# Start-up path: split first-weight load, PE warm-up, activation-table preloads, and per-block softplus and dt·u for blocks 0 and 1 of the first chunk

A Trainium2 kernel in raw Bass, reviewed for correctness before it was run.

## The reference

~~~python
import numpy as np
import jax
import jax.numpy as jnp
def _softmax(x, axis=-1):
    return jax.nn.softmax(x, axis=axis)
def _gelu(x):
    return jax.nn.gelu(x, approximate=True)
def _silu(x):
    return jax.nn.silu(x)
def _sigmoid(x):
    return jax.nn.sigmoid(x)
def _layernorm(x, axis=-1, eps=1e-05):
    m = jnp.mean(x, axis=axis, keepdims=True)
    v = jnp.var(x, axis=axis, keepdims=True)
    return (x - m) / jnp.sqrt(v + eps)
def _scatter_add(tgt, idx, src, axis=0):
    return tgt.at[idx].add(src)
def _segment_sum(src, seg, n):
    return jax.ops.segment_sum(src, seg, n)
kernel_name = 'mk_seq_postln_d1_jaxref_r4_10acc4'
def setup_inputs(seed: int=0):
    np.random.seed(seed)
    _w = jnp.asarray
    def _L0_attn_setup():
        import jax, jax.numpy as jnp
        import numpy as np
        D_MODEL = 256
        D_STATE = 16
        D_CONV = 4
        EXPAND = 2
        D_INNER = EXPAND * D_MODEL
        DT_RANK = D_MODEL // 16
        BATCH = 4
        SEQ = 512
        key = jax.random.key(seed)
        ks = jax.random.split(key, 9)
        s = lambda k, shape, sc: jax.random.normal(k, shape, jnp.float32) * sc
        x = s(ks[0], (BATCH, SEQ, D_MODEL), 1.0)
        W_in = s(ks[1], (2 * D_INNER, D_MODEL), D_MODEL ** (-0.5))
        conv_w = s(ks[2], (D_INNER, D_CONV), D_CONV ** (-0.5))
        conv_b = s(ks[3], (D_INNER,), 0.02)
        W_xproj = s(ks[4], (DT_RANK + 2 * D_STATE, D_INNER), D_INNER ** (-0.5))
        W_dt = s(ks[5], (D_INNER, DT_RANK), DT_RANK ** (-0.5))
        b_dt = jax.random.uniform(ks[6], (D_INNER,), jnp.float32, -4.0, -1.0)
        A_log = jnp.log(jnp.tile(jnp.arange(1, D_STATE + 1, dtype=jnp.float32), (D_INNER, 1)))
        D_skip = jnp.ones((D_INNER,), jnp.float32)
        W_out = s(ks[7], (D_MODEL, D_INNER), D_INNER ** (-0.5))
        return dict(x=x, W_in=W_in, conv_w=conv_w, conv_b=conv_b, W_xproj=W_xproj, W_dt=W_dt, b_dt=b_dt, A_log=A_log, D_skip=D_skip, W_out=W_out)
    _L0_attn_in = _L0_attn_setup()
    def _L0_ffn_setup():
        import jax, jax.numpy as jnp
        import numpy as np
        DIM = 256
        HIDDEN = 768
        SCALE = 1.0 / 127.0
        def _dequant(w_int, dtype):
            return w_int.astype(dtype) * jnp.asarray(SCALE, dtype)
        key = jax.random.key(seed)
        k_x, k_g, k_u, k_d = jax.random.split(key, 4)
        x = jax.random.normal(k_x, (4, 512, DIM), dtype=jnp.float32)
        w_gate = jax.random.randint(k_g, (HIDDEN, DIM), -127, 128, dtype=jnp.int32)
        w_up = jax.random.randint(k_u, (HIDDEN, DIM), -127, 128, dtype=jnp.int32)
        w_down = jax.random.randint(k_d, (DIM, HIDDEN), -127, 128, dtype=jnp.int32)
        return {'x': x, 'w_gate': w_gate, 'w_up': w_up, 'w_down': w_down}
    _L0_ffn_in = _L0_ffn_setup()
    _d = {'L0_attn_x': _L0_attn_in['x'], 'L0_attn_W_in': _L0_attn_in['W_in'], 'L0_attn_conv_w': _L0_attn_in['conv_w'], 'L0_attn_conv_b': _L0_attn_in['conv_b'], 'L0_attn_W_xproj': _L0_attn_in['W_xproj'], 'L0_attn_W_dt': _L0_attn_in['W_dt'], 'L0_attn_b_dt': _L0_attn_in['b_dt'], 'L0_attn_A_log': _L0_attn_in['A_log'], 'L0_attn_D_skip': _L0_attn_in['D_skip'], 'L0_attn_W_out': _L0_attn_in['W_out'], 'L0_ffn_w_gate': _L0_ffn_in['w_gate'], 'L0_ffn_w_up': _L0_ffn_in['w_up'], 'L0_ffn_w_down': _L0_ffn_in['w_down']}
    _x0 = _d['L0_attn_x']
    _d['L0_attn_x'] = jax.random.normal(jax.random.fold_in(jax.random.key(seed), 1), (8, 1024, 256), dtype=_x0.dtype)
    del _x0
    return _d
def reference(L0_attn_x, L0_attn_W_in, L0_attn_conv_w, L0_attn_conv_b, L0_attn_W_xproj, L0_attn_W_dt, L0_attn_b_dt, L0_attn_A_log, L0_attn_D_skip, L0_attn_W_out, L0_ffn_w_gate, L0_ffn_w_up, L0_ffn_w_down):
    def _L0_attn_ref(x, W_in, conv_w, conv_b, W_xproj, W_dt, b_dt, A_log, D_skip, W_out):
        import jax, jax.numpy as jnp
        import numpy as np
        D_MODEL = 256
        D_STATE = 16
        D_CONV = 4
        EXPAND = 2
        D_INNER = EXPAND * D_MODEL
        DT_RANK = D_MODEL // 16
        BATCH = 4
        SEQ = 512
        silu = jax.nn.silu
        xz = jnp.einsum('bld,ed->ble', x, W_in)
        xi, z = jnp.split(xz, 2, axis=-1)
        K = conv_w.shape[1]
        L = xi.shape[1]
        xpad = jnp.pad(xi, ((0, 0), (K - 1, 0), (0, 0)))
        xc = sum((xpad[:, k:k + L, :] * conv_w[:, k] for k in range(K)))
        u = silu(xc + conv_b)
        dbl = jnp.einsum('blc,ec->ble', u, W_xproj)
        dt = jax.nn.softplus(jnp.einsum('blr,cr->blc', dbl[..., :DT_RANK], W_dt) + b_dt)
        Bs = dbl[..., DT_RANK:DT_RANK + D_STATE]
        Cs = dbl[..., DT_RANK + D_STATE:]
        A = -jnp.exp(A_log)
        def step(h, inp):
            dt_t, B_t, C_t, u_t = inp
            dA = jnp.exp(dt_t[:, :, None] * A)
            h = h * dA + (dt_t * u_t)[:, :, None] * B_t[:, None, :]
            y = jnp.einsum('bcs,bs->bc', h, C_t)
            return (h, y)
        h0 = jnp.zeros((x.shape[0], D_INNER, D_STATE), x.dtype)
        xs = (jnp.swapaxes(dt, 0, 1), jnp.swapaxes(Bs, 0, 1), jnp.swapaxes(Cs, 0, 1), jnp.swapaxes(u, 0, 1))
        _, ys = jax.lax.scan(step, h0, xs)
        y = jnp.swapaxes(ys, 0, 1) + u * D_skip
        y = y * silu(z)
        return jnp.einsum('blc,dc->bld', y, W_out)
    def _L0_ffn_ref(x, w_gate, w_up, w_down):
        import jax, jax.numpy as jnp
        import numpy as np
        DIM = 256
        HIDDEN = 768
        SCALE = 1.0 / 127.0
        def _dequant(w_int, dtype):
            return w_int.astype(dtype) * jnp.asarray(SCALE, dtype)
        wg = _dequant(w_gate, x.dtype)
        wu = _dequant(w_up, x.dtype)
        wd = _dequant(w_down, x.dtype)
        gate = jnp.einsum('bsd,hd->bsh', x, wg)
        up = jnp.einsum('bsd,hd->bsh', x, wu)
        h = jax.nn.silu(gate) * up
        return jnp.einsum('bsh,dh->bsd', h, wd)
    x = L0_attn_x
    x = _layernorm(x + _L0_attn_ref(x, L0_attn_W_in, L0_attn_conv_w, L0_attn_conv_b, L0_attn_W_xproj, L0_attn_W_dt, L0_attn_b_dt, L0_attn_A_log, L0_attn_D_skip, L0_attn_W_out), axis=-1)
    x = _layernorm(x + _L0_ffn_ref(x, L0_ffn_w_gate, L0_ffn_w_up, L0_ffn_w_down), axis=-1)
    return x
_drawn_inputs = setup_inputs
def setup_inputs(seed=0):
    import zlib
    import numpy as np
    out = dict(_drawn_inputs(seed))
    spreads = {'L0_attn_D_skip': (1.0, 0.2)}
    factors = {'L0_attn_conv_b': 4.852}
    for name, (base, spread) in spreads.items():
        noise = np.random.default_rng([zlib.crc32(name.encode()), seed]).standard_normal(out[name].shape)
        drawn = base * np.exp(spread * noise) if base else spread * noise
        out[name] = jnp.asarray(drawn.astype(out[name].dtype))
    for name, factor in factors.items():
        out[name] = (out[name] * factor).astype(out[name].dtype)
    return out
~~~

## The kernel before

This version passed the check below.

Parts that the change does not touch are left out, as marked.

~~~python
from contextlib import ExitStack
import concourse.bass as bass
from concourse import mybir
P = 128
T = 512
TB = T // P
TS = 32
HTS = 8
DECAYS = 3
HS = 3
DM = 256
DI = 512
CB = DI // P
N = 16
R = 16
KW = 4
HD = 768
HB = HD // P
DH = DM // P
EPS = 1e-5
QUADS = CB * N // 4
LAPS = -(-QUADS // HS)
STEPS = CB * N
EXP_LN_SET = "natural_log_exp_and_others"
ALU = mybir.AluOpType
ACT = mybir.ActivationFunctionType
F32 = mybir.dt.float32
I32 = mybir.dt.int32
PE_SIDE = {
    (0, 1): [("sum", 14)], (0, 2): [("xi", 0)], (0, 3): [("xi", 1)], (1, 1): [("xi", 2)], (1, 2): [("sum", 15)],
    (1, 3): [("z", 0)], (2, 1): [("xi", 3), ("turn", 3)], (2, 3): [("sum", 0), ("z", 1), ("out", 0)],
    (3, 1): [("sum", 1)], (3, 3): [("z", 2)], (4, 1): [("z", 3)], (4, 2): [("out", 1)], (4, 3): [("sum", 2)],
    (5, 1): [("xproj", 0), ("sum", 3)], (5, 3): [("turn", 0)], (6, 1): [("sum", 4)],
    (6, 2): [("x1T", 0), ("x1T", 1)], (6, 3): [("dt", 0)], (7, 1): [("sum", 5)], (7, 2): [("dt", 1)],
    (7, 3): [("gate", 0)], (8, 1): [("sum", 6), ("dt", 2), ("dt", 3)], (8, 2): [("gate", 1)],
    (8, 3): [("gate", 2), ("up", 0)], (9, 0): [("up", 1)], (9, 1): [("sum", 7)], (9, 3): [("up", 2)],
    (10, 1): [("gate", 3), ("turn", 1), ("sum", 8)], (10, 3): [("gate", 4)], (11, 1): [("up", 3)],
    (11, 3): [("up", 4)], (12, 1): [("sum", 9), ("sum", 10)], (12, 3): [("gate", 5)], (13, 1): [("up", 5)],
    (13, 3): [("sum", 11)], (14, 1): [("turn", 2)], (14, 2): [("down", 0)], (15, 0): [("sum", 12)],
    (15, 1): [("down", 1)], (15, 3): [("sum", 13)],
}
ACT_SIDE = {
    (0, 0): [("hT", 60), ("log", 1)], (0, 1): [("hT", 61)], (0, 2): [("xi", 0), ("hT", 62), ("hT", 63)],
    (0, 3): [("xi", 1), ("hT", 0), ("hT", 1)], (1, 0): [("xi", 2)], (1, 2): [("hT", 2), ("hT", 3)],
    (2, 0): [("z", 0), ("y", 3), ("hT", 4), ("hT", 5)], (2, 1): [("xi", 3)], (2, 3): [("norm", 1)],
    (3, 1): [("hT", 6)], (3, 2): [("hT", 7), ("z", 1)], (4, 0): [("hT", 8), ("hT", 9)],
    (4, 1): [("hT", 10), ("hT", 11)],
    (4, 3): [("z", 2), ("hT", 12), ("u", 0), ("sz", 0), ("sz", 1), ("z", 3), ("sz", 2), ("hT", 13), ("hT", 14), ("u", 1), ("sz", 3), ("u", 2), ("u", 3), ("hT", 15)],
    (5, 0): [("hT", 16)], (5, 1): [("hT", 17)], (5, 2): [("xproj", 0), ("y", 0), ("hT", 18)],
    (6, 0): [("hT", 19), ("hT", 20), ("norm", 0)], (6, 1): [("hT", 21), ("x1T", 0), ("hT", 22), ("hT", 23)],
    (6, 2): [("x1T", 1), ("hT", 24)], (7, 0): [("hT", 25), ("bias", 0)],
    (7, 1): [("bias", 1), ("hT", 26), ("hT", 27)], (7, 3): [("tanh", 0), ("hT", 28), ("bias", 2)],
    (8, 0): [("hT", 29)], (8, 1): [("bias", 3), ("hT", 30), ("tanh", 1), ("hT", 31)], (8, 3): [("tanh", 2)],
    (9, 2): [("hT", 32), ("hT", 33)], (9, 3): [("hT", 34)], (10, 0): [("hT", 35), ("y", 1)],
    (10, 1): [("hT", 36)], (10, 3): [("hT", 37), ("tanh", 3), ("hT", 38)], (11, 1): [("hT", 39)],
    (11, 2): [("hT", 40), ("hT", 41), ("tanh", 4)], (11, 3): [("hT", 42)], (12, 0): [("hT", 43)],
# ... lines 57 to 61 left out
DVE_SIDE = {
# ... lines 63 to 71 left out
POOL_SIDE = {
# ... lines 73 to 76 left out
RING = 2
DENSE = [
# ... lines 79 to 83 left out
HEAD = ("xi", "xproj", "dt")
TAIL = ("out", "x1T", "gate", "up", "down")
class Chunk:
# ... lines 87 to 95 left out
    def tokens(self):
        return self.row * (2 * T) + self.half * T
def wait(eng, sem, value):
    if not isinstance(value, int) or value > 0:
        eng.wait_ge(sem, value)
def decay_slot(parity, i):
    return (i + parity * (STEPS % DECAYS)) % DECAYS
# ... lines 103 to 135 left out
def mamba_ffn(nc, x, xT, W_inT, conv_w, conv_b, W_xT, W_dtT, b_dt, A_log, D_skip, W_outT,
              w_gT, w_uT, w_dT, out):
    ROWS = x.shape[0] // (2 * T)
    bc_dram = nc.dram_tensor("bc_scratch", [2 * N, T], F32, kind="Internal").ap()
    with ExitStack() as ctx:
        def sb(name, shape, dt=F32):
            return ctx.enter_context(nc.sbuf_tensor(name, shape, dt))
        def pb(name):
            return ctx.enter_context(nc.psum_tensor(name, [P, 512], F32))
        def sem(name):
            return ctx.enter_context(nc.semaphore(name))
# ... lines 147 to 186 left out
        shift = sb("shift", [P, 2, TB])
        spare_g = sb("spare_g", [P, TB])
        tp = [pb(f"tp{i}") for i in range(2)]
        yb = pb("yb")
        ring = [pb(f"ring{i}") for i in range(RING)]
        decay = [pb(f"decay{i}") for i in range(DECAYS)]
        def hidden_block(m):
            return xi[:, m, KW - 1:] if m < CB else hid[:, m - CB, :]
        def bank(what, i):
            return ring[ring_slot(what, i)]
        l_in = sem("l_in"); l_cv = sem("l_cv"); l_w = sem("l_w"); l_xt = [sem("l_xt0"), sem("l_xt1")]; l_res = sem("l_res")
        st_bc = sem("st_bc"); l_c = sem("l_c"); l_b = [sem(f"l_b{g}") for g in range(4)]
        st_out = sem("st_out")
        p_t = sem("p_t"); p_y = sem("p_y"); p_xi = sem("p_xi"); p_z = sem("p_z"); p_x = sem("p_x")
        p_dt = sem("p_dt"); p_turn = sem("p_turn"); p_out = sem("p_out"); p_x1T = sem("p_x1T")
        p_gate = sem("p_gate"); p_up = sem("p_up"); p_down = sem("p_down")
        a_da = sem("a_da"); a_ev = sem("a_ev"); a_xi = sem("a_xi"); a_u = sem("a_u"); a_z = sem("a_z")
        a_sz = sem("a_sz"); a_xb = sem("a_xb"); a_dbl = sem("a_dbl"); a_e = sem("a_e"); a_ln = sem("a_ln")
        a_y = sem("a_y"); a_x1T = sem("a_x1T"); a_th = sem("a_th"); a_x1 = sem("a_x1"); a_o = sem("a_o"); a_set = sem("a_set")
        v_h = sem("v_h"); v_y = sem("v_y"); v_conv = sem("v_conv"); v_mn = sem("v_mn"); v_dt = sem("v_dt")
        v_r1 = sem("v_r1"); v_s1 = sem("v_s1"); v_gs = sem("v_gs")
        v_hid = sem("v_hid"); v_r2 = sem("v_r2"); v_s2 = sem("v_s2"); v_set = sem("v_set")
        g_set = sem("g_set"); g_zero = sem("g_zero"); g_dr = sem("g_dr"); g_dc = sem("g_dc"); g_y = sem("g_y")
        g_head = sem("g_head"); g_dtu = sem("g_dtu")
        g_n = [sem("g_n1"), sem("g_n2")]
        conv_loads = [
            (cw[:, :, :], conv_w.rearrange("(a p) n -> p a n", p=P)),
            (cbias[:, :], conv_b),
        ]
        loads = [
            (w_x[:, :, :], W_xT.rearrange("(a p) n -> p a n", p=P)),
            (w_dt[0:R, :], W_dtT),
            (bdt[:, :], b_dt),
            (a_neg[:, :, :], A_log.rearrange("(a p) n -> p a n", p=P)),
            (dsk[:, :], D_skip),
            (w_out[:, :, :], W_outT.rearrange("(a p) n -> p a n", p=P)),
            (w_g[:, :, :].bitcast(I32), w_gT.rearrange("(a p) n -> p a n", p=P)),
            (w_u[:, :, :].bitcast(I32), w_uT.rearrange("(a p) n -> p a n", p=P)),
            (w_d[:, :, :].bitcast(I32), w_dT.rearrange("(a p) n -> p a n", p=P)),
        ]
        ALL_LOADED = 16 * (1 + len(loads))
        SETUP_V = 4
        block = ctx.enter_context(nc.Block())
        @block.sync
        def _(eng):
            def load_xt(k):
                eng.dma_start(xt[:, k.parity, :, :],
                              xT[:, bass.ds(k.tokens(), T)].rearrange("(a p) t -> p a t", p=P))\
                   .then_inc(l_xt[k.parity], 16)
            def spread_bc(k, b_first=False):
                wait(eng, a_dbl, k.count(2, 2))
                eng.dma_start(bc_dram, dbl[R:R + 2 * N, :]).then_inc(st_bc, 16)
# ... lines 239 to 242 left out
                for n in range(N):
                    g, s = n // 4, n % 4
                    eng.dma_start(c_col[s:P - 3 + s:4, g, :], bc_dram[N + n, :].rearrange("(b t) -> t b", t=TS),
                                  allow_slow_non_contiguous=True).then_inc(l_c, 16)
            def load_b(g):
                src = bc_dram[4 * g:4 * g + 4, :].rearrange("(o n) t -> o n t", o=1)
# ... lines 249 to 254 left out
            def load_res(k):
                wait(eng, st_out, k.count(16, 0))
                eng.dma_start(res[:, :, :],
                              x[bass.ds(k.tokens(), T), :].rearrange("(a p) d -> p a d", p=P))\
                   .then_inc(l_res, 16)
            def chunk(k, tail, head, more, late=True):
                if late:
                    store(k + -2)
                if tail:
                    load_res(k + -1)
                if head:
                    spread_bc(k + 1)
                if more:
                    if tail:
                        wait(eng, p_up, k.count(6, 0))
                    else:
                        wait(eng, p_z, k.count(4, 4))
                    load_xt(k + 2)
                if head:
                    for g in range(4):
                        wait(eng, g_dr, k.count(32, 24 + 2 * g + 2))
                        load_b(g)
            load_xt(Chunk(0, 0))
            for half in (slice(0, DI), slice(DI, 2 * DI)):
                eng.dma_start(w_in[:, :, half], W_inT[:, half].rearrange("(a p) n -> p a n", p=P))\
                   .then_inc(l_in if half.start == 0 else l_w, 16)
                if half.start == 0:
                    for dst, src in conv_loads:
                        eng.dma_start(dst, src).then_inc(l_cv, 16)
            eng.wait_ge(g_zero, 2)
            for dst, src in loads:
                eng.dma_start(dst, src).then_inc(l_w, 16)
            load_xt(Chunk(0, 1))
            spread_bc(Chunk(0, 0), b_first=True)
            for half in range(2):
                chunk(Chunk(0, half), half == 1, True, True, False)
            with eng.Fori(1, ROWS - 1) as row:
                for half in range(2):
                    chunk(Chunk(row, half), True, True, True)
            for half in range(2):
                chunk(Chunk(ROWS - 1, half), True, half == 0, False)
            kl = Chunk(ROWS - 1, 1)
            store(kl + -1)
            load_res(kl)
            store(kl)
            eng.wait_ge(st_out, 2 * ROWS * 16)
        @block.gpsimd
        def _(eng):
            tt = nc.gpsimd.tensor_tensor
            def drive_unit(k, j):
                cb, n = j // 8, 2 * (j % 8)
                wait(eng, v_h, k.count(STEPS, 2 * (j - 4) + 2))
                if cb == 0 and n % 4 == 0:
                    wait(eng, l_b[n // 4], k.count(16, 16))
                if j % 16 == 0:
                    wait(eng, g_dtu, k.count(2, j // 16 + 1))
                src = dtu[:, cb, :].rearrange("p (o t) -> p o t", o=1).to_broadcast([P, 2, T])
                tt(drive[:, j % 4, :, :], src, b_all[:, n:n + 2, :], ALU.mult).then_inc(g_dr, 1)
            def diagonals(k, g):
                if g == 0:
                    wait(eng, l_c, k.count(16 * N, 16 * N))
                wait(eng, p_y, k.count(64, -64 + 4 * (12 + g) + 4))
                mask = of_token[:, :].rearrange("p (o t) -> p o t", o=1).to_broadcast([P, N, TS])
                col = c_col[:, g, :].rearrange("p (b o) -> p b o", o=1).to_broadcast([P, N, TS])
                tt(diag_c[:, g, :, :], mask, col, ALU.mult).then_inc(g_dc, 1)
            def gate_y(k, cb):
                wait(eng, v_y, k.count(4, cb + 1))
                wait(eng, a_sz, k.count(4, cb + 1))
                tt(yg[:, cb, :], yg[:, cb, :], sz[:, cb, :], ALU.mult).then_inc(g_y, 1)
            def heads(k):
                wait(eng, v_conv, k.count(12, 0))
                tt(spare_g[:, :], eps[:, :], minus[:, :], ALU.mult)
                if k.parity:
                    nc.gpsimd.tensor_copy(xi[:, :, 0:KW - 1], xi[:, :, T:T + KW - 1]).then_inc(g_head, 1)
                else:
                    nc.gpsimd.memset(xi[:, :, 0:KW - 1], 0.0).then_inc(g_head, 1)
            def dt_times_u(k, half):
                two = slice(2 * half, 2 * half + 2)
                wait(eng, v_dt, k.count(2, half + 1))
                wait(eng, g_dr, k.count(32, -32 + 16 * (half + 1)))
                tt(dtu[:, two, :], dt[:, two, :], u[:, k.parity, two, :], ALU.mult).then_inc(g_dtu, 1)
            def scale_and_shift(k, norm):
                wait(eng, (v_s1, v_s2)[norm], k.count(8, 8))
                wait(eng, (a_x1, a_o)[norm], k.count(4, 0))
                tt(var[:, norm, :], mv[:, norm, :, 1], eps[:, :], ALU.add).then_inc(g_n[norm], 1)
                tt(shift[:, norm, :], mv[:, norm, :, 0], minus[:, :], ALU.mult).then_inc(g_n[norm], 1)
                eng.wait_ge(g_n[norm], k.count(4, 1))
                tt(rstd[:, norm, :], var[:, norm, :], half_neg[:, :], ALU.pow).then_inc(g_n[norm], 1)
                eng.wait_ge(g_n[norm], k.count(4, 3))
                tt(shift[:, norm, :], shift[:, norm, :], rstd[:, norm, :], ALU.mult).then_inc(g_n[norm], 1)
            def side(k, q, j, tail, head, late, first):
                for what, i in POOL_SIDE.get((q, j), []):
                    if what == "gate":
                        if i < CB - 1:
                            gate_y(k, i)
                        elif not first:
                            gate_y(k + -1, i)
                    if what == "std" and (late if i else tail):
                        scale_and_shift(k + (-2 if i else -1), i)
                    if what == "diag" and i == 0 and head:
                        diagonals(k + 1, 0)
                    if what == "diag" and i > 0 and not first:
                        diagonals(k, i)
                    if what == "heads" and head:
                        heads(k + 2)
                    if what == "dtu":
                        if i == 0 and head:
                            dt_times_u(k + 1, 0)
                        if i == 1:
                            dt_times_u(k, 1)
            def chunk(k, tail, head, late=True, first=False):
                side(k, 0, -1, tail, head, late, first)
                for q in range(QUADS):
                    for j in range(2):
                        drive_unit(k, 2 * q + j)
                        side(k, q, j, tail, head, late, first)
                        if first and q in (1, 2):
                            diagonals(k, 2 * q + j - 2)
            nc.gpsimd.memset(w_dt[:, :], 0.0).then_inc(g_zero, 1)
            nc.gpsimd.memset(dbl[:, :], 0.0).then_inc(g_zero, 1)
            nc.gpsimd.memset(ident[:, :], 0.0).then_inc(g_set, 1)
            nc.gpsimd.memset(half_neg[:, :], -0.5).then_inc(g_set, 1)
            nc.gpsimd.memset(eps[:, :], EPS).then_inc(g_set, 1)
            nc.gpsimd.memset(minus[:, :], -1.0).then_inc(g_set, 1)
            nc.gpsimd.memset(of_token[:, :], 1.0).then_inc(g_set, 1)
            eng.wait_ge(g_set, 5)
            nc.gpsimd.affine_select(out=ident[:, :], in_=ident[:, :], compare_op=ALU.not_equal, fill=1.0,
                                    base=0, pattern=[[-1, P]], channel_multiplier=1).then_inc(g_set, 1)
            eng.wait_ge(g_set, 6)
            for base, sign in ((0, 1), (3, -1)):
                nc.gpsimd.affine_select(out=of_token[:, :], in_=of_token[:, :], compare_op=ALU.is_ge,
                                        fill=0.0, base=base, pattern=[[-4 * sign, TS]],
                                        channel_multiplier=sign).then_inc(g_set, 1)
                eng.wait_ge(g_set, 7 if sign > 0 else 8)
            k0 = Chunk(0, 0)
            heads(k0)
            heads(k0 + 1)
            dt_times_u(k0, 0)
            for half in range(2):
                chunk(Chunk(0, half), half == 1, True, False, half == 0)
            with eng.Fori(1, ROWS - 1) as row:
                for half in range(2):
                    chunk(Chunk(row, half), True, True)
            for half in range(2):
                chunk(Chunk(ROWS - 1, half), True, half == 0)
            kl = Chunk(ROWS - 1, 1)
            scale_and_shift(kl + -1, 1)
            gate_y(kl, CB - 1)
            scale_and_shift(kl, 0)
            scale_and_shift(kl, 1)
        @block.scalar
        def _(eng):
            act = nc.scalar.activation
            def decay_step(k, i):
                cb, n = i // N, i % N
                wait(eng, v_h, k.count(STEPS, decay_before(k.parity, i) + 1))
                if i % 32 == 0:
                    wait(eng, v_dt, k.count(2, i // 32 + 1))
                act(decay[decay_slot(k.parity, i)][:, :], dt[:, cb, :], ACT.Exp,
                    scale=a_neg[:, cb, n:n + 1]).then_inc(a_da, 1)
            def evacuate(k, g):
                wait(eng, p_t, k.count(64, g + 1))
                wait(eng, p_y, k.count(64, g - HTS + 1))
                act(hT[:, g % HTS, :], tp[g % 2][:, :], ACT.Copy).then_inc(a_ev, 1)
            def copy_xi(k, cb):
                wait(eng, p_xi, k.count(4, cb + 1))
                wait(eng, g_head, k.count(1, 1))
                wait(eng, v_dt, k.count(2, -1 + cb // 2))
                if cb == 0:
                    wait(eng, p_down, k.count(2, -4))
                act(acc[:, cb, :], bank("xi", cb)[:, :], ACT.Identity, scale=cw[:, cb, KW - 1:KW],
                    bias=cbias[:, cb:cb + 1]).then_inc(a_xi, 1)
                act(xi[:, cb, KW - 1:], bank("xi", cb)[:, :], ACT.Copy).then_inc(a_xi, 1)
            def copy_z(k, cb):
                wait(eng, p_z, k.count(4, cb + 1))
                wait(eng, g_y, k.count(4, cb - 3))
                act(sz[:, cb, :], bank("z", cb)[:, :], ACT.Copy).then_inc(a_z, 1)
            def copy_y(k, cb):
                wait(eng, p_y, k.count(64, 16 * (cb + 1)))
                wait(eng, p_turn, k.count(4, cb))
                act(yt[:, :], yb[:, :], ACT.Copy).then_inc(a_y, 1)
            def silu_u(k, cb):
                wait(eng, v_conv, k.count(12, 3 * (cb + 1)))
                wait(eng, v_y, k.count(4, -4))
                act(u[:, k.parity, cb, :], acc[:, cb, :], ACT.Silu).then_inc(a_u, 1)
            def silu_z(k, cb):
                eng.wait_ge(a_z, k.count(4, cb + 1))
                act(sz[:, cb, :], sz[:, cb, :], ACT.Silu).then_inc(a_sz, 1)
            def copy_dbl(k):
                wait(eng, p_x, k.count(1, 1))
                wait(eng, st_bc, k.count(16, 0))
                for b in range(2):
                    act(dbl[0:R + 2 * N, b * T // 2:(b + 1) * T // 2], bank("xproj", 0)[b * P // 2:b * P // 2 + R + 2 * N, 0:T // 2],
                        ACT.Copy).then_inc(a_dbl, 1)
            def add_bias(k, cb):
                wait(eng, p_dt, k.count(4, cb + 1))
                act(acc[:, cb, :], bank("dt", cb)[:, :], ACT.Identity, bias=bdt[:, cb:cb + 1]).then_inc(a_xb, 1)
            def softplus_log(k, half):
                two = dt[:, 2 * half:2 * half + 2, :]
                wait(eng, v_mn, k.count(2, half + 1))
                act(two, two, ACT.Exp).then_inc(a_e, 1)
                eng.wait_ge(a_e, k.count(2, half + 1))
                act(two, two, ACT.Ln, bias=1.0).then_inc(a_ln, 1)
            def copy_x1T(k, dh):
                wait(eng, p_x1T, k.count(2, dh + 1))
                act(xt[:, (k.parity + 1) % 2, dh, :], bank("x1T", dh)[:, :], ACT.Copy).then_inc(a_x1T, 1)
            def normalise(k, norm, done):
                wait(eng, g_n[norm], k.count(4, 4))
                for tb in range(TB):
                    act(res[:, tb, :], res[:, tb, :], ACT.Identity, scale=rstd[:, norm, tb:tb + 1],
                        bias=shift[:, norm, tb:tb + 1]).then_inc(done, 1)
            def tanh_gate(k, m, more):
                wait(eng, p_gate, k.count(6, m + 1))
                if m == 0 and more:
                    wait(eng, g_head, (k + 3).count(1, 1))
                act(hidden_block(m), bank("gate", m)[:, :], ACT.Tanh, scale=0.5).then_inc(a_th, 1)
            def side(k, q, j, tail, head, late, first):
                for what, i in ACT_SIDE.get((q, j), []):
                    if what == "hT":
# ... lines 474 to 483 left out
                    if what == "sz":
                        silu_z(k, i)
                    if what == "xproj" and head:
                        copy_dbl(k + 1)
                    if what == "bias" and head:
                        add_bias(k + 1, i)
                    if what == "log" and i == 0 and head:
                        nc.scalar.preload_act_table_set(EXP_LN_SET)
                        softplus_log(k + 1, 0)
                    if what == "log" and i == 1:
                        softplus_log(k, 1)
                    if what == "y":
                        if i < CB - 1:
                            copy_y(k, i)
                        elif not first:
                            copy_y(k + -1, i)
                    if what == "norm" and (late if i else tail):
                        normalise(k + (-2 if i else -1), i, (a_x1, a_o)[i])
                    if what == "x1T" and tail:
                        copy_x1T(k + -1, i)
                    if what == "tanh" and tail:
                        tanh_gate(k + -1, i, head)
            def chunk(k, tail, head, late=True, first=False):
                side(k, 0, -1, tail, head, late, first)
                for q in range(QUADS):
                    for j in range(4):
                        i = 4 * q + 2 + j
                        if i < STEPS:
                            decay_step(k, i)
                        elif head:
                            decay_step(k + 1, i - STEPS)
                        side(k, q, j, tail, head, late, first)
            k0 = Chunk(0, 0)
            eng.wait_ge(l_cv, 16 * len(conv_loads))
            for cb in range(CB):
                copy_xi(k0, cb)
            for cb in range(CB):
                silu_u(k0, cb)
            copy_dbl(k0)
            nc.scalar.preload_act_table_set(EXP_LN_SET)
            eng.wait_ge(l_w, ALL_LOADED)
            act(a_neg[:, :, :], a_neg[:, :, :], ACT.Exp).then_inc(a_set, 1)
            for cb in range(CB):
                add_bias(k0, cb)
            softplus_log(k0, 0)
            eng.wait_ge(v_set, SETUP_V)
            decay_step(k0, 0)
            decay_step(k0, 1)
            for half in range(2):
                chunk(Chunk(0, half), half == 1, True, False, half == 0)
            with eng.Fori(1, ROWS - 1) as row:
                for half in range(2):
                    chunk(Chunk(row, half), True, True)
            for half in range(2):
                chunk(Chunk(ROWS - 1, half), True, half == 0)
            kl = Chunk(ROWS - 1, 1)
            for g in range(60, 64):
                evacuate(kl, g)
            copy_y(kl, CB - 1)
            normalise(kl + -1, 1, a_o)
            normalise(kl, 0, a_x1)
            for dh in range(DH):
                copy_x1T(kl, dh)
            for m in range(HB):
                tanh_gate(kl, m, False)
            normalise(kl, 1, a_o)
        @block.vector
        def _(eng):
            tt, ts, stt = nc.vector.tensor_tensor, nc.vector.tensor_scalar, nc.vector.scalar_tensor_tensor
            def scan(k, i):
                q = i // 4
# ... lines 555 to 569 left out
            def add_skip(k, cb):
# ... lines 571 to 574 left out
                stt(yg[:, cb, :], u[:, k.parity, cb, :], dsk[:, cb:cb + 1], bank("turn", cb)[:, :], ALU.mult, ALU.add)\
                    .then_inc(v_y, 1)
            def conv(k, cb, part):
                if part == 0:
                    wait(eng, a_xi, k.count(8, 2 * cb + 2))
                for tap in ((2,), (1, 0))[part]:
                    if tap < 2:
                        eng.wait_ge(v_conv, k.count(12, 3 * cb + 2 - tap))
                    stt(acc[:, cb, :], xi[:, cb, tap:tap + T], cw[:, cb, tap:tap + 1], acc[:, cb, :],
                        ALU.mult, ALU.add).then_inc(v_conv, 1)
            def clamp(k, half):
                two = slice(2 * half, 2 * half + 2)
                wait(eng, a_xb, k.count(4, 2 * half + 2))
                wait(eng, a_da, k.count(STEPS, -STEPS + 32 * (half + 1)))
                ts(dt[:, two, :], acc[:, two, :], 40.0, None, ALU.min).then_inc(v_mn, 1)
            def softplus_max(k, half):
                two = slice(2 * half, 2 * half + 2)
                wait(eng, a_ln, k.count(2, half + 1))
                tt(dt[:, two, :], acc[:, two, :], dt[:, two, :], ALU.max).then_inc(v_dt, 1)
            def add_and_stats(k, i, norm, ready, what, done, stat):
                wait(eng, ready, k.count(2, i + 1))
                if norm == 0 and i == 0:
                    wait(eng, l_res, k.count(16, 16))
                two = res[:, 2 * i:2 * i + 2, :]
                tt(two, bank(what, i)[:, :].rearrange("p (a d) -> p a d", a=2), two, ALU.add).then_inc(done, 1)
                eng.wait_ge(done, k.count(2, i + 1))
                for tb in (2 * i, 2 * i + 1):
                    nc.vector.bn_stats(stats[:, norm, tb, :], res[:, tb, :]).then_inc(stat, 1)
# ... lines 603 to 606 left out
            def gate_silu(k, m):
                wait(eng, a_th, k.count(6, m + 1))
                stt(hidden_block(m), hidden_block(m), 1.0, bank("gate", m)[:, :], ALU.add, ALU.mult).then_inc(v_gs, 1)
            def hidden(k, m):
                wait(eng, p_up, k.count(6, m + 1))
                eng.wait_ge(v_gs, k.count(6, m + 1))
                tt(hidden_block(m), bank("up", m)[:, :], hidden_block(m), ALU.mult).then_inc(v_hid, 1)
            def rest_of_layer(k, what, i):
                if what == "r1":
# ... lines 616 to 620 left out
                if what == "r2":
                    add_and_stats(k, i, 1, p_down, "down", v_r2, v_s2)
            def side(k, q, j, tail, head, first):
                for what, i, *part in DVE_SIDE.get((q, j), []):
                    if what == "clamp":
# ... lines 626 to 629 left out
                    if what == "max":
                        if i == 1:
                            softplus_max(k, 1)
                        elif head:
                            softplus_max(k + 1, 0)
                    if what == "conv" and head:
                        conv(k + 1, i, part[0])
                    if what == "skip":
                        if i < CB - 1:
                            add_skip(k, i)
                        elif not first:
                            add_skip(k + -1, i)
                    if tail:
                        rest_of_layer(k + -1, what, i)
            def chunk(k, tail, head, first=False):
                side(k, 0, -1, tail, head, first)
                for q in range(QUADS):
                    for j in range(4):
                        scan(k, 4 * q + j)
                        side(k, q, j, tail, head, first)
            k0 = Chunk(0, 0)
            eng.wait_ge(l_cv, 16 * len(conv_loads))
            for cb in range(CB):
                conv(k0, cb, 0)
                conv(k0, cb, 1)
            eng.wait_ge(l_w, ALL_LOADED)
            for w, s in ((w_g, 1.0 / 127.0), (w_u, 1.0 / 127.0)):
                ts(w[:, :, :], w[:, :, :].bitcast(I32), s, None, ALU.mult).then_inc(v_set, 1)
            ts(w_d[:, :, :], w_d[:, :, :].bitcast(I32), 1.0 / 127.0, 0.5, ALU.mult, ALU.mult)\
                .then_inc(v_set, 1)
            eng.wait_ge(a_set, 1)
            ts(a_neg[:, :, :], a_neg[:, :, :], -1.0, None, ALU.mult).then_inc(v_set, 1)
            clamp(k0, 0)
            softplus_max(k0, 0)
            for half in range(2):
                chunk(Chunk(0, half), half == 1, True, half == 0)
            with eng.Fori(1, ROWS - 1) as row:
                for half in range(2):
                    chunk(Chunk(row, half), True, True)
            for half in range(2):
                chunk(Chunk(ROWS - 1, half), True, half == 0)
            kl = Chunk(ROWS - 1, 1)
            add_skip(kl, CB - 1)
            for at in sorted(DVE_SIDE):
                for what, i, *part in DVE_SIDE[at]:
                    rest_of_layer(kl, what, i)
        @block.tensor
        def _(eng):
            mm = nc.tensor.matmul
            def transposes(k, g):
                q, f = g // 4, g % 4
# ... lines 681 to 683 left out
                for b in range(4):
                    t0 = h_offset(k.parity, q) + (4 * f + b) * TS
                    last = nc.tensor.transpose(tp[g % 2][:, b * P:(b + 1) * P],
                                               h[:, h_slot(k.parity, q), t0:t0 + TS, :].rearrange("p t s -> p (t s)"),
                                               ident[:, :])
                last.then_inc(p_t, 1)
            def sum_states(k, g):
# ... lines 691 to 700 left out
                last.then_inc(p_y, 1)
            def product(bank, pairs, done):
                for i, (lhsT, rhs) in enumerate(pairs):
                    last = mm(bank, lhsT, rhs, start=i == 0, stop=i == len(pairs) - 1)
                last.then_inc(done, 1)
            def left(k, what, n):
                evacuated = {
# ... lines 708 to 759 left out
            def turn_x1(k, dh):
# ... lines 761 to 764 left out
                last.then_inc(p_x1T, 1)
            def gate_up(k, m, weight, to, done):
                if m == 0:
                    wait(eng, a_x1T, k.count(2, 2))
# ... lines 769 to 802 left out
            def side(k, q, j, kind, kind_of_previous):
                for what, i in PE_SIDE.get((q, j), []):
                    if what == "sum":
                        of = k if i < QUADS - 2 else k + -1
                        if of is k or kind != "first":
                            for g in range(4 * i, 4 * i + 4):
                                sum_states(of, g)
                    elif in_chunk((what, i), kind):
                        room(k, what, i, kind, kind_of_previous)
                        dense(k, what, i)
            def chunk(k, kind, kind_of_previous):
                side(k, 0, -1, kind, kind_of_previous)
                for q in range(QUADS):
                    for j in range(4):
                        if q >= 1:
                            transposes(k, 4 * (q - 1) + j)
                        elif kind != "first":
                            transposes(k + -1, 4 * (QUADS - 1) + j)
                        side(k, q, j, kind, kind_of_previous)
            eng.wait_ge(l_in, 16)
            before = Chunk(0, 0) + -1
            in_ring = {}
            for what, i in [item for item in DENSE if item[0] in HEAD]:
                if what == "xproj":
                    eng.wait_ge(l_w, ALL_LOADED)
                slot = ring_slot(what, i)
                if slot in in_ring:
                    left(before, *in_ring[slot])
                dense(before, what, i)
                in_ring[slot] = (what, i)
            for what, i in in_ring.values():
                left(before, what, i)
            eng.wait_ge(g_set, 6)
            eng.wait_ge(v_set, SETUP_V)
            chunk(Chunk(0, 0), "first", None)
            chunk(Chunk(0, 1), "steady", "first")
            with eng.Fori(1, ROWS - 1) as row:
                for half in range(2):
                    chunk(Chunk(row, half), "steady", "steady")
# ... lines 842 to 852 left out
def kernel(L0_attn_x, L0_attn_W_in, L0_attn_conv_w, L0_attn_conv_b, L0_attn_W_xproj, L0_attn_W_dt,
# ... lines 854 to 869 left out
    args = [nc.dram_tensor(k, v.shape, mybir.dt.from_np(v.dtype), kind="ExternalInput").ap()
            for k, v in arrays.items()]
    out = nc.dram_tensor("out", x.shape, F32, kind="ExternalOutput").ap()
# ... lines 873 to 876 left out
~~~

## The change

The change shortens the prologue before the first scan step. The first 128 columns of `w_in` get their own DMA so that the `xi` 0 product can start early. The PE is warmed with zero matmuls while the loads run, and activation tables are preloaded ahead of use. For blocks 0 and 1 of the first chunk, softplus and dt·u run one channel block at a time, with the product moved to the vector engine under new `f_*` semaphores, so decay and drive can begin once block 0 is ready. The steady-state counters keep their old values through one stand-in increment of `g_dtu`.

~~~diff
--- before.py
+++ after.py
@@ -21,8 +21,9 @@
 QUADS = CB * N // 4
 LAPS = -(-QUADS // HS)
 STEPS = CB * N
 EXP_LN_SET = "natural_log_exp_and_others"
+SILU_SET = "silu_and_others"
 ALU = mybir.AluOpType
 ACT = mybir.ActivationFunctionType
 F32 = mybir.dt.float32
 I32 = mybir.dt.int32
@@ -208,8 +209,9 @@
         v_hid = sem("v_hid"); v_r2 = sem("v_r2"); v_s2 = sem("v_s2"); v_set = sem("v_set")
         g_set = sem("g_set"); g_zero = sem("g_zero"); g_dr = sem("g_dr"); g_dc = sem("g_dc"); g_y = sem("g_y")
         g_head = sem("g_head"); g_dtu = sem("g_dtu")
         g_n = [sem("g_n1"), sem("g_n2")]
+        f_mn = sem("f_mn"); f_e = sem("f_e"); f_ln = sem("f_ln"); f_dt = sem("f_dt"); f_dtu = sem("f_dtu")
         conv_loads = [
             (cw[:, :, :], conv_w.rearrange("(a p) n -> p a n", p=P)),
             (cbias[:, :], conv_b),
         ]
@@ -274,12 +276,11 @@
                     for g in range(4):
                         wait(eng, g_dr, k.count(32, 24 + 2 * g + 2))
                         load_b(g)
             load_xt(Chunk(0, 0))
-            for half in (slice(0, DI), slice(DI, 2 * DI)):
-                eng.dma_start(w_in[:, :, half], W_inT[:, half].rearrange("(a p) n -> p a n", p=P))\
-                   .then_inc(l_in if half.start == 0 else l_w, 16)
-                if half.start == 0:
+            for part, done in ((slice(0, P), l_in), (slice(P, DI), l_in), (slice(DI, 2 * DI), l_w)):
+                eng.dma_start(w_in[:, :, part], W_inT[:, part].rearrange("(a p) n -> p a n", p=P)).then_inc(done, 16)
+                if part.start == 0:
                     for dst, src in conv_loads:
                         eng.dma_start(dst, src).then_inc(l_cv, 16)
             eng.wait_ge(g_zero, 2)
             for dst, src in loads:
@@ -300,14 +301,16 @@
             eng.wait_ge(st_out, 2 * ROWS * 16)
         @block.gpsimd
         def _(eng):
             tt = nc.gpsimd.tensor_tensor
-            def drive_unit(k, j):
+            def drive_unit(k, j, first=False):
                 cb, n = j // 8, 2 * (j % 8)
                 wait(eng, v_h, k.count(STEPS, 2 * (j - 4) + 2))
                 if cb == 0 and n % 4 == 0:
                     wait(eng, l_b[n // 4], k.count(16, 16))
-                if j % 16 == 0:
+                if first and j in (0, 8):
+                    eng.wait_ge(f_dtu, j // 8 + 1)
+                elif j % 16 == 0:
                     wait(eng, g_dtu, k.count(2, j // 16 + 1))
                 src = dtu[:, cb, :].rearrange("p (o t) -> p o t", o=1).to_broadcast([P, 2, T])
                 tt(drive[:, j % 4, :, :], src, b_all[:, n:n + 2, :], ALU.mult).then_inc(g_dr, 1)
             def diagonals(k, g):
@@ -365,14 +368,15 @@
             def chunk(k, tail, head, late=True, first=False):
                 side(k, 0, -1, tail, head, late, first)
                 for q in range(QUADS):
                     for j in range(2):
-                        drive_unit(k, 2 * q + j)
+                        drive_unit(k, 2 * q + j, first)
                         side(k, q, j, tail, head, late, first)
                         if first and q in (1, 2):
                             diagonals(k, 2 * q + j - 2)
             nc.gpsimd.memset(w_dt[:, :], 0.0).then_inc(g_zero, 1)
             nc.gpsimd.memset(dbl[:, :], 0.0).then_inc(g_zero, 1)
+            nc.gpsimd.memset(hT[:, 0, :], 0.0).then_inc(g_zero, 1)
             nc.gpsimd.memset(ident[:, :], 0.0).then_inc(g_set, 1)
             nc.gpsimd.memset(half_neg[:, :], -0.5).then_inc(g_set, 1)
             nc.gpsimd.memset(eps[:, :], EPS).then_inc(g_set, 1)
             nc.gpsimd.memset(minus[:, :], -1.0).then_inc(g_set, 1)
@@ -388,9 +392,9 @@
                 eng.wait_ge(g_set, 7 if sign > 0 else 8)
             k0 = Chunk(0, 0)
             heads(k0)
             heads(k0 + 1)
-            dt_times_u(k0, 0)
+            tt(spare_g[:, :], eps[:, :], minus[:, :], ALU.mult).then_inc(g_dtu, 1)
             for half in range(2):
                 chunk(Chunk(0, half), half == 1, True, False, half == 0)
             with eng.Fori(1, ROWS - 1) as row:
                 for half in range(2):
@@ -404,12 +408,14 @@
             scale_and_shift(kl, 1)
         @block.scalar
         def _(eng):
             act = nc.scalar.activation
-            def decay_step(k, i):
+            def decay_step(k, i, first=False):
                 cb, n = i // N, i % N
                 wait(eng, v_h, k.count(STEPS, decay_before(k.parity, i) + 1))
-                if i % 32 == 0:
+                if first and i == 0:
+                    eng.wait_ge(f_dt, 1)
+                elif i % 32 == 0 or first and i == N:
                     wait(eng, v_dt, k.count(2, i // 32 + 1))
                 act(decay[decay_slot(k.parity, i)][:, :], dt[:, cb, :], ACT.Exp,
                     scale=a_neg[:, cb, n:n + 1]).then_inc(a_da, 1)
             def evacuate(k, g):
@@ -508,28 +514,35 @@
                 for q in range(QUADS):
                     for j in range(4):
                         i = 4 * q + 2 + j
                         if i < STEPS:
-                            decay_step(k, i)
+                            decay_step(k, i, first)
                         elif head:
                             decay_step(k + 1, i - STEPS)
                         side(k, q, j, tail, head, late, first)
             k0 = Chunk(0, 0)
+            nc.scalar.preload_act_table_set(SILU_SET)
             eng.wait_ge(l_cv, 16 * len(conv_loads))
             for cb in range(CB):
                 copy_xi(k0, cb)
             for cb in range(CB):
                 silu_u(k0, cb)
+            nc.scalar.preload_act_table_set(EXP_LN_SET)
             copy_dbl(k0)
-            nc.scalar.preload_act_table_set(EXP_LN_SET)
             eng.wait_ge(l_w, ALL_LOADED)
             act(a_neg[:, :, :], a_neg[:, :, :], ACT.Exp).then_inc(a_set, 1)
-            for cb in range(CB):
-                add_bias(k0, cb)
-            softplus_log(k0, 0)
+            add_bias(k0, 0)
+            add_bias(k0, 1)
+            for cb, (mn, e, ln) in enumerate(((f_mn, f_e, f_ln), (v_mn, a_e, a_ln))):
+                eng.wait_ge(mn, 1)
+                act(dt[:, cb, :], dt[:, cb, :], ACT.Exp).then_inc(e, 1)
+                eng.wait_ge(e, 1)
+                act(dt[:, cb, :], dt[:, cb, :], ACT.Ln, bias=1.0).then_inc(ln, 1)
             eng.wait_ge(v_set, SETUP_V)
-            decay_step(k0, 0)
-            decay_step(k0, 1)
+            decay_step(k0, 0, True)
+            add_bias(k0, 2)
+            decay_step(k0, 1, True)
+            add_bias(k0, 3)
             for half in range(2):
                 chunk(Chunk(0, half), half == 1, True, False, half == 0)
             with eng.Fori(1, ROWS - 1) as row:
                 for half in range(2):
@@ -658,10 +671,16 @@
             ts(w_d[:, :, :], w_d[:, :, :].bitcast(I32), 1.0 / 127.0, 0.5, ALU.mult, ALU.mult)\
                 .then_inc(v_set, 1)
             eng.wait_ge(a_set, 1)
             ts(a_neg[:, :, :], a_neg[:, :, :], -1.0, None, ALU.mult).then_inc(v_set, 1)
-            clamp(k0, 0)
-            softplus_max(k0, 0)
+            for cb, done in enumerate((f_mn, v_mn)):
+                eng.wait_ge(a_xb, cb + 1)
+                ts(dt[:, cb, :], acc[:, cb, :], 40.0, None, ALU.min).then_inc(done, 1)
+            for cb, (ln, done) in enumerate(((f_ln, f_dt), (a_ln, v_dt))):
+                eng.wait_ge(ln, 1)
+                tt(dt[:, cb, :], acc[:, cb, :], dt[:, cb, :], ALU.max).then_inc(done, 1)
+                eng.wait_ge(done, 1)
+                tt(dtu[:, cb, :], dt[:, cb, :], u[:, 0, cb, :], ALU.mult).then_inc(f_dtu, 1)
             for half in range(2):
                 chunk(Chunk(0, half), half == 1, True, half == 0)
             with eng.Fori(1, ROWS - 1) as row:
                 for half in range(2):
@@ -818,12 +837,17 @@
                             transposes(k, 4 * (q - 1) + j)
                         elif kind != "first":
                             transposes(k + -1, 4 * (QUADS - 1) + j)
                         side(k, q, j, kind, kind_of_previous)
+            eng.wait_ge(g_zero, 3)
+            for _ in range(3):
+                mm(tp[0][:, :], hT[:, 0, 0:P], hT[:, 0, :], start=True, stop=True)
             eng.wait_ge(l_in, 16)
             before = Chunk(0, 0) + -1
             in_ring = {}
             for what, i in [item for item in DENSE if item[0] in HEAD]:
+                if (what, i) == ("xi", 1):
+                    eng.wait_ge(l_in, 32)
                 if what == "xproj":
                     eng.wait_ge(l_w, ALL_LOADED)
                 slot = ring_slot(what, i)
                 if slot in in_ring:
~~~

## The check

The check is the build for the chip, then a run in the instruction-level simulator with its race detector on. The run must end, and the outputs must be finite and agree with the reference within bounds. The ways it can end:

A. it passes
B. a data race: two accesses to the same memory (SBUF, PSUM or DRAM) that nothing orders, a PSUM bank conflict among them
C. a semaphore race: a wait that different increments can meet, or an increment or clear that is not ordered with a wait and can change what the wait sees
D. deadlock or hang: instructions wait on each other for ever, whether the build finds the cycle, the simulator stops, or the run times out
E. NaN or inf turns up in an output or on the way
F. wrong values: finite, but they differ from the reference by more than the check allows
G. a read of memory that was never written or still holds another tile's data, or an access out of bounds
H. the build refuses the kernel: no space, an operand or instruction that the hardware rules do not allow, or a check of the builder such as low-precision accumulation
I. the chip stops the program with an error

## The review, before the run

**`l_in`, the riskiest place.** The old code put one DMA on `l_in` and waited for 16, so the wait had one meaning. The new loop issues `slice(0, P)` and `slice(P, DI)`, both with `.then_inc(done, 16)` on `l_in`. No wait on the sync engine separates them; only the two `l_cv` DMAs are issued in between. The total is 32.

The tensor engine first does `eng.wait_ge(l_in, 16)` and reads `w_in[:, :, 0:P]` for `xi` 0. Only before `("xi", 1)` does it wait for 32. At the first wait both transfers can be in flight. The Trainium skill's "DMA: Bandwidth & Descriptors" says a DMA's 16 increments come separately from its engines, that completion is not FIFO per issuing engine, and that two in-flight DMAs sharing a semaphore can pass an intermediate wait early. For example, 10 from the first and 6 from the second make 16, with part of the first 128 columns not landed.

The rest of the kernel avoids this pattern. `l_xt` has one semaphore per parity and `l_b` one per group. `l_cv`, `l_w` and `l_c` are waited on only at the full total of what was issued. A detector that requires a fixed set of increments behind each wait should reject `l_in >= 16`. The wait for 32 is sound, and a separate semaphore for the second part would cure the first wait.

**`l_w`.** It still gets one `w_in` part plus nine loads, 160 in all, equal to `ALL_LOADED`. Safe.

**`g_zero`.** There are three memsets in Pool order. Sync needs the first two and PE needs three. The increments come from one in-order engine, as `g_set` already does. Safe.

**Warm-up.** PE reads `hT[:, 0, :]` after `g_zero` 3, so it is initialised. `tp[0]` is overwritten later by transposes on the same engine. ACT's first write of that slot follows `p_t`, which comes after the warm-up in PE order. Safe.

**First-chunk softplus.** `add_bias` 0 and 1 give `a_xb` 1 and 2, and the DVE clamps wait `cb + 1`. `f_mn`, `f_e`, `f_ln` and `f_dt` each get one increment and are waited on at 1. Block 1 increments `v_mn`, `a_e`, `a_ln` and `v_dt` once each, the same totals as the old first half, so the later waits at 2 still fit. Safe.

**`dt` readers.** `decay_step` 0 waits `f_dt`, step 16 waits `v_dt` 1 through `first and i == N`, and step 32 waits `v_dt` 2. Safe.

**`dtu`.** DVE writes blocks 0 and 1 after waiting for its own max, and reads `u` after `a_xb`, which follows `silu_u` on ACT. Pool units 0 and 8 wait `f_dtu` 1 and 2. Unit 16 waits `g_dtu` 2: the stand-in plus `dt_times_u(k, 1)`. Pool's next write of those blocks follows both waits. Safe.

**Deadlock.** ACT reaches `add_bias` 2 only after `f_dt` and `v_set` 4. DVE needs `a_set`, `a_xb` 2 and the two Ln results, all earlier in ACT's stream. PE's `dt` 2 and 3 need ring slots freed by `add_bias` 0 and 1. PE's final `left` waits need `a_xb` 4, which the two interleaved calls supply before the chunk. No cycle found.

**`acc` reuse.** `copy_xi` of the next chunk waits `v_dt` 1, which follows both maxes in DVE order. Safe.

**Tables and numerics.** Silu runs under `SILU_SET`; exp and ln run after `EXP_LN_SET`. The set name is not confirmed by any shown line, a small build risk. The arithmetic is unchanged.

Least trusted: `eng.wait_ge(l_in, 16)` with two unordered DMAs behind it. A pass remains possible if the detector treats DMAs of one queue as ordered. It might also report the unprotected `w_in` read as a data race instead.

A 0.19, B 0.07, C 0.67, D 0.02, E 0.01, F 0.01, G 0.01, H 0.02, I 0.00

Forecast: C.

## The result

The version failed with a semaphore race.

~~~text
SemaphoreRace: PE (I-6493) waits for semaphore $100 l_in >= 16, which can be met by SP (I-53) (incremented it to 16) and also by SP (I-56) (incremented it to 32): on hardware the wait may pass after either.
~~~

## The repair

A later version passed the same check. Against the failing version:

~~~diff
--- before.py
+++ after.py
@@ -181,27 +181,28 @@
         yt = sb("yt", [P, T])
         yg = sb("yg", [P, CB, T])
         hid = sb("hid", [P, HB - CB, T])
         stats = sb("stats", [P, 2, TB, 6])
         mv = sb("mv", [P, 2, TB, 2])
         var = sb("var", [P, 2, TB])
         rstd = sb("rstd", [P, 2, TB])
         shift = sb("shift", [P, 2, TB])
         spare_g = sb("spare_g", [P, TB])
+        spare_f = sb("spare_f", [P, 1])
         tp = [pb(f"tp{i}") for i in range(2)]
         yb = pb("yb")
         ring = [pb(f"ring{i}") for i in range(RING)]
         decay = [pb(f"decay{i}") for i in range(DECAYS)]
         def hidden_block(m):
             return xi[:, m, KW - 1:] if m < CB else hid[:, m - CB, :]
         def bank(what, i):
             return ring[ring_slot(what, i)]
-        l_in = sem("l_in"); l_cv = sem("l_cv"); l_w = sem("l_w"); l_xt = [sem("l_xt0"), sem("l_xt1")]; l_res = sem("l_res")
+        l_in = [sem("l_in0"), sem("l_in1")]; l_cv = sem("l_cv"); l_w = sem("l_w"); l_xt = [sem("l_xt0"), sem("l_xt1")]; l_res = sem("l_res")
         st_bc = sem("st_bc"); l_c = sem("l_c"); l_b = [sem(f"l_b{g}") for g in range(4)]
         st_out = sem("st_out")
         p_t = sem("p_t"); p_y = sem("p_y"); p_xi = sem("p_xi"); p_z = sem("p_z"); p_x = sem("p_x")
         p_dt = sem("p_dt"); p_turn = sem("p_turn"); p_out = sem("p_out"); p_x1T = sem("p_x1T")
         p_gate = sem("p_gate"); p_up = sem("p_up"); p_down = sem("p_down")
         a_da = sem("a_da"); a_ev = sem("a_ev"); a_xi = sem("a_xi"); a_u = sem("a_u"); a_z = sem("a_z")
         a_sz = sem("a_sz"); a_xb = sem("a_xb"); a_dbl = sem("a_dbl"); a_e = sem("a_e"); a_ln = sem("a_ln")
         a_y = sem("a_y"); a_x1T = sem("a_x1T"); a_th = sem("a_th"); a_x1 = sem("a_x1"); a_o = sem("a_o"); a_set = sem("a_set")
         v_h = sem("v_h"); v_y = sem("v_y"); v_conv = sem("v_conv"); v_mn = sem("v_mn"); v_dt = sem("v_dt")
@@ -271,19 +272,19 @@
                         wait(eng, p_up, k.count(6, 0))
                     else:
                         wait(eng, p_z, k.count(4, 4))
                     load_xt(k + 2)
                 if head:
                     for g in range(4):
                         wait(eng, g_dr, k.count(32, 24 + 2 * g + 2))
                         load_b(g)
             load_xt(Chunk(0, 0))
-            for part, done in ((slice(0, P), l_in), (slice(P, DI), l_in), (slice(DI, 2 * DI), l_w)):
+            for part, done in ((slice(0, P), l_in[0]), (slice(P, DI), l_in[1]), (slice(DI, 2 * DI), l_w)):
                 eng.dma_start(w_in[:, :, part], W_inT[:, part].rearrange("(a p) n -> p a n", p=P)).then_inc(done, 16)
                 if part.start == 0:
                     for dst, src in conv_loads:
                         eng.dma_start(dst, src).then_inc(l_cv, 16)
             eng.wait_ge(g_zero, 2)
             for dst, src in loads:
                 eng.dma_start(dst, src).then_inc(l_w, 16)
             load_xt(Chunk(0, 1))
             spread_bc(Chunk(0, 0), b_first=True)
@@ -387,19 +388,19 @@
             eng.wait_ge(g_set, 6)
             for base, sign in ((0, 1), (3, -1)):
                 nc.gpsimd.affine_select(out=of_token[:, :], in_=of_token[:, :], compare_op=ALU.is_ge,
                                         fill=0.0, base=base, pattern=[[-4 * sign, TS]],
                                         channel_multiplier=sign).then_inc(g_set, 1)
                 eng.wait_ge(g_set, 7 if sign > 0 else 8)
             k0 = Chunk(0, 0)
             heads(k0)
             heads(k0 + 1)
-            tt(spare_g[:, :], eps[:, :], minus[:, :], ALU.mult).then_inc(g_dtu, 1)
+            nc.gpsimd.memset(spare_f[:, :], 0.0).then_inc(g_dtu, 1)
             for half in range(2):
                 chunk(Chunk(0, half), half == 1, True, False, half == 0)
             with eng.Fori(1, ROWS - 1) as row:
                 for half in range(2):
                     chunk(Chunk(row, half), True, True)
             for half in range(2):
                 chunk(Chunk(ROWS - 1, half), True, half == 0)
             kl = Chunk(ROWS - 1, 1)
             scale_and_shift(kl + -1, 1)
@@ -835,24 +836,24 @@
                     for j in range(4):
                         if q >= 1:
                             transposes(k, 4 * (q - 1) + j)
                         elif kind != "first":
                             transposes(k + -1, 4 * (QUADS - 1) + j)
                         side(k, q, j, kind, kind_of_previous)
             eng.wait_ge(g_zero, 3)
             for _ in range(3):
                 mm(tp[0][:, :], hT[:, 0, 0:P], hT[:, 0, :], start=True, stop=True)
-            eng.wait_ge(l_in, 16)
+            eng.wait_ge(l_in[0], 16)
             before = Chunk(0, 0) + -1
             in_ring = {}
             for what, i in [item for item in DENSE if item[0] in HEAD]:
                 if (what, i) == ("xi", 1):
-                    eng.wait_ge(l_in, 32)
+                    eng.wait_ge(l_in[1], 16)
                 if what == "xproj":
                     eng.wait_ge(l_w, ALL_LOADED)
                 slot = ring_slot(what, i)
                 if slot in in_ring:
                     left(before, *in_ring[slot])
                 dense(before, what, i)
                 in_ring[slot] = (what, i)
             for what, i in in_ring.values():
                 left(before, what, i)
~~~

## Which parts matter

Each of these was run through the same check:

- only the part of the repair at lines 190 to 190 (from `tp = [pb(f"tp{i}") for i in range(2)]`) of the failing version: failed with a semaphore race, as before
- the repair without its part at lines 396 to 396 (from `tt(spare_g[:, :], eps[:, :], minus[:, :], ALU.mult).then_inc(g_dtu, 1)`) of the failing version: failed with a data race ("RaceCondition: Single-core race (core 0) / WRITE(spare_g) without proper synchronization with prior op WRITE(spare_g) which is Pool instruction #19, but this WRITE is only synchronized with Pool instructions through #18. / Prior Instruction I-354 :  PL TensorTensor wait:S[v_conv]>=12 out=[dt.float32@spare_g_set:[[4, 128], [1, 4]]] in=[dt.float32@eps_set:[[4, 128], [1, 4]], dt.float32@minus_set:[[4, 128], [1, 4]]] op=AluOpType.mult ")

## Why

**The fault.** The change splits the first half of `w_in` into two transfers that share one semaphore:

`for part, done in ((slice(0, P), l_in), (slice(P, DI), l_in), (slice(DI, 2 * DI), l_w)):`

Each transfer ends with `.then_inc(done, 16)`, so `l_in` is raised to 32 in total. The sync engine issues the two `conv_loads` DMAs between them and waits for nothing.

The tensor engine then runs `eng.wait_ge(l_in, 16)` before the first `xi` product, and only at `("xi", 1)` waits for 32. When the wait for 16 starts, both transfers may be in flight. Nothing on the sync queue makes the second one start after that wait has passed, so 16 does not name one transfer.

The message says this: `l_in >= 16` "can be met by SP (I-53) (incremented it to 16) and also by SP (I-56) (incremented it to 32)". The gap between the two numbers fits the two `conv_loads` DMAs issued between the two parts. In the version before the change a single DMA raised `l_in`, to 16, so the same wait had one meaning.

**What removes it.** The repair makes `l_in` a pair, sends the first part to `l_in[0]` and the second to `l_in[1]`, and waits for 16 on each. Each wait is now the full total of exactly one DMA. This is a cure: the first product cannot start before its own 128 columns have landed, and the early start is kept.

The part runs agree. Adding only `spare_f = sb("spare_f", [P, 1])` leaves the semaphore race as before. The repair without the stand-in line no longer reports the semaphore race.

**A second fault behind the first.** That second run stops on a data race on `spare_g`. The line `tt(spare_g[:, :], eps[:, :], minus[:, :], ALU.mult).then_inc(g_dtu, 1)` is unchanged from the failing version, so the fault was already there, and the first run had reported only the semaphore race.

The prior writer in the message waits on `v_conv` for 12. That is the `spare_g` write inside `heads(k0 + 1)`, whose wait is `k.count(12, 0)`. The stand-in follows on the same engine with no wait between, so two writes of the same bytes are unordered.

The repair lets the stand-in write `spare_f` through `memset`, with the same increment of `g_dtu`. The overlap is gone and the count is unchanged. No run separates the new buffer from the change of instruction; the message points at the shared bytes.

**Not concerned.** The warm-up matmuls, the table preloads, the per-block softplus and the other `f_*` waits are the same in the passing version. The intermediate wait `eng.wait_ge(g_zero, 2)`, with three increments in all, also stays and passes: those increments come one by one from Pool instructions, not from DMAs.

**Not settled.** No run shows whether stale weights would have changed the output. A single wait for 32 before the first product should also be sound for `l_in`, at the cost of the early start: not run.

## On a chip

Yes, it can do harm. By the Trainium skill's "DMA: Bandwidth & Descriptors", each engine of a DMA raises the semaphore on its own, and a wait on a semaphore shared by two DMAs in flight can pass before the earlier one has fully landed, with stale partitions observed on trn2 in one test program; here the first `xi` product could read columns of `w_in` that have not arrived. For the `spare_g` overlap no harm is shown: both writes store `eps * minus`, and no printed line reads `spare_g`.

## The review in hindsight

The review chose C and named the exact line. The deciding step was counting the DMAs behind the wait: "both transfers can be in flight", then a sum such as 10 from the first and 6 from the second. Comparing this with the kernel's other load semaphores confirmed it.

It has one real flaw. On `dtu` it wrote "Unit 16 waits `g_dtu` 2: the stand-in plus `dt_times_u(k, 1)`" and closed the item as safe. It counted the stand-in's increment but did not ask what the instruction writes. The line names `spare_g`, and `heads(k0 + 1)`, printed just above it, writes `spare_g` too, with no wait between the two. That write race was a second failure, visible before any run, and the review's list of buffers never mentions `spare_g`.

## What to carry to other kernels

When a DMA is split so that a consumer can start on the first piece, give each piece its own semaphore, or wait only for the full total; the Trainium skill's "DMA: Bandwidth & Descriptors" asks for one semaphore per in-flight slot. When an instruction is added only for its increment, check its output buffer as well as its count: a dummy write into a shared scratch tile can race with the previous dummy write, even on the same engine. After repairing the first reported race, expect that another may have been hidden behind it.
